# A change to a kernel

A Trainium2 kernel in raw Bass. Each change is traced through the code before it is run; then its result is given, and at the end why.

## The kernel

This version passes the check below. Parts that the changes do not touch are left out, as marked.

~~~python
from contextlib import ExitStack
import numpy as np
import concourse.bass as bass
from concourse import mybir
ALU = mybir.AluOpType
ACT = mybir.ActivationFunctionType
F32 = mybir.dt.float32
F32R = mybir.dt.float32r
P = 128
NB = 2
SEQ = 4096
D = 256
# ... lines 13 to 23 left out
NE = 16
# ... lines 25 to 28 left out
CH = GROUP // P
STEPS = SEQ // GROUP
MGROUP = 512
MT = MGROUP // P
# ... lines 33 to 38 left out
EW = KD * 2 * INTER + D
CAP = SEQ * NB + P
ROWS = NE * CAP + NE * P
TILES = NB * SEQ // P
BLOCKS = NB * SEQ * TOPK // P + NE
PAIRS = BLOCKS // 2
MAGIC = 12582912.0
KEPT = 13
RW = D + 2
U32 = mybir.dt.uint32
I32 = mybir.dt.int32
def build(nc, t, x2_dram, h_dram, h2_dram, par_dram, cs_dram, xs_dram, ys_dram, out):
    ctx = ExitStack()
    def sb(name, shape, dt=F32):
        return ctx.enter_context(nc.sbuf_tensor(name, shape, dt))
    taken = []
    def sem(name):
        taken.append(nc.alloc_semaphore(name=name))
        return taken[-1]
# ... lines 58 to 60 left out
            def _(sp):
                for semaphore, per_step in counts[0::3]:
                    sp.sem_inc(semaphore, per_step)
            @block.vector
            def _(dve):
                for semaphore, per_step in counts[1::3]:
                    dve.sem_inc(semaphore, per_step)
            @block.gpsimd
            def _(pool):
                for semaphore, per_step in counts[2::3]:
                    pool.sem_inc(semaphore, per_step)
# ... lines 72 to 76 left out
    with ctx:
        bank = [ctx.enter_context(nc.psum_tensor(f"bank{n}", [P, 512], F32)) for n in range(8)]
        mod = [sb(f"mod{b}", [P, 4, KD]) for b in range(NB)]
        gate_b_row = [sb(f"gb_row{b}", [P, D]) for b in range(NB)]
        ident = sb("ident", [P, P])
        minus_half = sb("minus_half", [P, MT])
        gate_ln = sb("gate_ln", [P, NB, 2, D])
        run = sb("run", [P, NE])
        sparse = ExitStack()
        expert_tiles = []
        def tables():
            expert_tiles.extend([sb("shared_hi", [P, EW], F32R), sb("shared_lo", [P, EW], F32R),
                                 sb("x2_kept", [P, KEPT * MT, D])])
            expert_tiles.extend(sparse.enter_context(nc.sbuf_tensor(name, shape, dt)) for name, shape, dt in (
                ("wh", [P, NE, EW], F32R), ("wl", [P, NE, EW], F32R), ("rows_at", [1, PAIRS, 2], I32),
                ("weights_at", [1, PAIRS, 2], I32)))
            return expert_tiles
# ... lines 94 to 96 left out
        sh, sl, x2, wh, wl, rows_at, weights_at = expert_tiles
# ... lines 98 to 104 left out
def stand_alone(eng, counter):
    eng.sem_inc(counter, 1)
def prepare_tokens(nc, sem, t, mod, gate_b_row, gate_ln, ident, minus_half, bank, win, wout, wglu, after, far, convw,
# ... lines 108 to 110 left out
    ALL = CHUNKS * H
    XBUF = 4
    with ExitStack() as ctx:
        def sb(name, shape, dt=F32):
            return ctx.enter_context(nc.sbuf_tensor(name, shape, dt))
        def two(name, shape, dt=F32):
# ... lines 117 to 124 left out
        raw = [sb(f"raw_w{n}", [P, cols]) for n, cols in enumerate((IN_COLS, IN_COLS, KI * D, KD * 2 * D))]
# ... lines 126 to 135 left out
        st = two("pst", [P, MT, 6])
# ... lines 137 to 142 left out
        sums = sb("sums", [P, PIECES, ALL // P, P], F32R)
# ... lines 144 to 149 left out
            sem("p_" + n) for n in ("cond_in", "wmod_in", "ident_in", "lnw_in", "silu_done", "wide_done", "cols_ps",
                                    "gates_ps", "mod_done", "half_done"))
# ... lines 152 to 154 left out
        hi_done = sem("pw_hi")
# ... lines 156 to 165 left out
        stored = [sem(f"p_stored{n}") for n in range(2)]
        link = sem("p_link")
# ... lines 168 to 184 left out
        consts = [(w_dt, "W_dt"), (rms, "rms_w"), (upto, "upto"), (after_raw, "after"), (far_raw, "far"), (convw, "conv_w"),
                  (convb, "conv_b"), (dtb, "dt_bias"), (negA, "A_log"), (dcol, "D_col"), (glub, "glu_b")] + route_consts
        CONSTS = 16 * len(consts)
        ones = route_consts[0][0]
# ... lines 189 to 191 left out
        with nc.Block() as block:
# ... lines 193 to 199 left out
                def store(n):
                    sp.wait_ge(hT_done, KD * (n + 1))
                    sp.dma_start(rows(h_dram[0], n).rearrange("s p k t -> p k s t"),
                                 hT[n % 2][:, :, :].rearrange("p k (s t) -> p k s t", t=GROUP)
                                 ).then_inc(stored[n % 2], 16)
# ... lines 205 to 345 left out
                def then_wait(ins):
                    links[0] += 1
                    ins.then_inc(link, 1)
                    dve.wait_ge(link, links[0])
# ... lines 350 to 461 left out
            def _(pool):
                pool.wait_ge(half_done, 1)
                for n in range(GROUPS):
                    pool.wait_ge(eps_done, n + 1)
                    pool.tensor_tensor(rs[n % 2][:, :], rs[n % 2][:, :], minus_half[:, :], ALU.pow
                                       ).then_inc(root_done, 1)
def mixer(nc, sem, prime, clear_semaphores, tables, t, mod, gate_b_row, gate_ln, ident, minus_half, bank, run, h_dram, h2_dram, par_dram,
          cs_dram, x2_dram, xs_dram):
    with ExitStack() as ctx:
        inner = ctx.enter_context(ExitStack())
        def sb(name, shape, dt=F32):
            return inner.enter_context(nc.sbuf_tensor(name, shape, dt))
        def both(name, shape, dt=F32):
            return [sb(f"{name}{b}", shape, dt) for b in range(NB)]
        def kept(name, shape, dt=F32):
            return ctx.enter_context(nc.sbuf_tensor(name, shape, dt, side="right"))
        def both_kept(name, shape, dt=F32):
            return [kept(f"{name}{b}", shape, dt) for b in range(NB)]
        counts = []
# ... lines 481 to 485 left out
        win = [sb(f"win_{h}", [P, KD, IN_COLS], F32R) for h in ("hi", "lo")]
        wout = [sb(f"wout_{h}", [P, KI, D], F32R) for h in ("hi", "lo")]
        wglu = [sb(f"wglu_{h}", [P, KD, 2 * D], F32R) for h in ("hi", "lo")]
        after = sb("after", [P, P], F32R)
# ... lines 490 to 494 left out
        ones = kept("ones", [P, P])
# ... lines 496 to 500 left out
        prepare_tokens(nc, sem, t, mod, gate_b_row, gate_ln, ident, minus_half, bank, win, wout, wglu, after, far,
                       convw, convb, skip_w, glub,
                       [(ones, "ones"), (earlier, "earlier"), (gatew, "gate_w"), (gateb, "gate_b"), (slot0, "slot0"),
                        (tail_of, "tail_of")], h_dram, par_dram, cs_dram)
# ... lines 505 to 511 stand in the diff
        hTh = both("hTh", [P, KD, GROUP], F32R)
        hTl = both("hTl", [P, KD, GROUP], F32R)
        zs = both("zs", [P, CH, DI])
        xc = both("xc", [P, MC, TAPS - 1 + GROUP])
# ... lines 516 to 533 left out
        h2 = [[kept(f"h2_{b}{p}", [P, KD, GROUP]) for p in range(2)] for b in range(NB)]
# ... lines 535 to 544 left out
        val = kept("val", [P, MT, NE])
# ... lines 546 to 549 left out
        with nc.Block() as block:
            @block.sync
            def _(sp):
                sp.dma_start(dec[0][0:EROWS, 0, :, :], t["minus_head"]).then_inc(set_in, 16)
            @block.scalar
            def _(act):
                act.wait_ge(set_in, 16)
                for c in range(CH):
                    act.activation(ends_i[c][:, :, :], dec[0][0:EROWS, 0, :, :], ACT.Copy)
            @block.gpsimd
            def _(pool):
                for b in range(NB):
                    pool.memset(state[b][:, :], 0.0)
                    pool.memset(xc[b][:, :, GROUP:GROUP + TAPS - 1], 0.0)
                pool.memset(best[:, :, :], 3.0e38)
                pool.memset(run[:, :], 0.0)
# ... lines 566 to 591 left out
        st_done = sems("st_done", CH)
# ... lines 593 to 607 left out
        tanh_done = sems("tanh_done", 1)
        ag_done = sems("ag_done", 1)
        y2_done = sems("y2_done", 1)
        y2T_ps = sems("y2T_ps", 1)
# ... lines 612 to 616 left out
        stored = sems("x2_stored", 16)
# ... lines 618 to 622 left out
        h2_done = sems("h2_done", 1)
        h2_stored = sems("h2_stored", 16)
# ... lines 625 to 627 left out
        rows_done = sems("rows_done", 1)
# ... lines 629 to 640 left out
        prime(counts)
        held_dve = sem("held_dve")
        held_pool = sem("held_pool")
# ... lines 644 to 650 stand in the diff
            return not isinstance(value, int) or value > 0
        def up_to(value, top):
            return min(value, top) if isinstance(value, int) else value
        def turn_x2(pe, b, g, p):
            pe.wait_ge(xn_done[b], g + 1)
            pe.wait_ge(yTl_done[1 - b], up_to(CH * (g + b) + 1, CH * (STEPS + 1)))
            pe.wait_ge(tanh2_done[b], g)
            xn = sg[b][:, :, :].rearrange("p k t -> p (k t)")
            for k in range(KD):
                for c in range(CH):
                    last = pe.transpose(Q(1 - b, 0)[:, k * GROUP + c * P:k * GROUP + (c + 1) * P],
                                        xn[:, c * D + k * P:c * D + (k + 1) * P], ident[:, :])
            last.then_inc(xT2_ps[b], 1)
        def logits(pe, b, g, p):
            pe.wait_ge(h2_done[b], g + 1)
            for c in range(CH):
                for k in range(KD):
                    last = pe.matmul(Q(1 - b, 0)[:, c * NE:(c + 1) * NE], h2[b][p][:, k, c * P:(c + 1) * P],
                                     gatew[:, k, :], start=(k == 0), stop=(k == KD - 1))
            last.then_inc(logit_ps[b], 1)
        def turn_rows(pe, b, g, p):
            pe.wait_ge(h2_done[b], g + 1)
            pe.wait_ge(st_done[b], up_to(CH * (g + 3), CH * (STEPS + 1)))
            pe.wait_ge(rows_done[b], g)
            if b == 1:
                pe.wait_ge(pos_read, g + 1)
            for c in range(CH):
                for k in range(KD):
# ... lines 679 to 690 stand in the diff
                pe.matmul(POS[:, (c + 1) * NE:MT * NE].rearrange("p (c e) -> p c e", e=NE), ones[:, :],
                          mask[:, c, :].unsqueeze(1).to_broadcast([P, MT - 1 - c, NE]),
                          start=False, stop=False, skip_group_check=True)
            pe.matmul(POS[:, 0:MT * NE].rearrange("p (c e) -> p c e", e=NE), ones[:, :],
                      run[:, :].unsqueeze(1).to_broadcast([P, MT, NE]),
                      start=False, stop=True, skip_group_check=True).then_inc(pos_ps, 1)
        def normalize(act, b, g, p):
            act.wait_ge(nmr_done[b], g + 1)
            xn = sg[b][:, :, :].rearrange("p k t -> p (k t)")
            for c in range(CH):
                last = act.activation(xn[:, c * D:(c + 1) * D], xr[b][:, c, :], ACT.Identity,
                                      bias=nmr[b][:, c:c + 1], scale=rs[b][:, c:c + 1])
            last.then_inc(xn_done[b], 1)
        def modulate(act, b, g, p):
            act.wait_ge(xT2_ps[b], g + 1)
            act.wait_ge(h2_stored[b], 16 * g)
            if above_zero(g - 1):
                act.wait_ge(rows_ps[b], g - 1)
            for k in range(KD):
                last = act.activation(h2[b][p][:, k, :], Q(1 - b, 0)[:, k * GROUP:(k + 1) * GROUP], ACT.Identity,
                                      bias=mod[b][:, 3, k:k + 1], scale=mod[b][:, 2, k:k + 1])
            last.then_inc(h2_done[b], 1)
        def score_tanh(act, b, g, p):
            act.wait_ge(logit_ps[b], g + 1)
            if above_zero(g - 1):
                act.wait_ge(placed_done, g - 1)
            act.activation(score[p][:, CH * b:CH * (b + 1), :].rearrange("p c e -> p (c e)"),
                           Q(1 - b, 0)[:, 0:CH * NE], ACT.Tanh, scale=0.5).then_inc(tanh2_done[b], 1)
        def copy_rows(act, b, g, p):
            act.wait_ge(rows_ps[b], g + 1)
            act.wait_ge(placed_done, g + 1)
            if g > 1:
                act.wait_ge(scattered[b], SENT * (g - 1))
            for k in range(TOPK):
                act.activation(rows[b][:, :, k, 0:D], Q(b, 3)[:, :].rearrange("p (c d) -> p c d", c=CH), ACT.Copy)
            act.activation(rows[b][:, :, :, D:RW], tail_of[:, CH * b:CH * (b + 1), :, :], ACT.Copy
                           ).then_inc(rows_done[b], 1)
        def shift_of_norm3(dve, b, g, p):
            dve.wait_ge(root3[b], g + 1)
            dve.scalar_tensor_tensor(nmr[b][:, :], mv[b][:, :, 0], -1.0, rs[b][:, :], ALU.mult, ALU.mult
                                     ).then_inc(nmr_done[b], 1)
        def choose(dve, g, p):
            n = [0]
            def then_wait(ins):
                n[0] += 1
                ins.then_inc(chosen_link, 1)
                dve.wait_ge(chosen_link, CHOSEN * g + n[0])
# ... lines 738 to 756 left out
            then_wait(dve.tensor_reduce(wsum[:, :], wsel[:, :, :], mybir.AxisListType.X, ALU.add))
            then_wait(dve.reciprocal(wsum[:, :], wsum[:, :]))
            then_wait(dve.scalar_tensor_tensor(wsel[:, :, :], wsel[:, :, :], ROUTE_SCALE,
                                               wsum[:, :].unsqueeze(2).to_broadcast([P, MT, NE]),
# ... lines 761 to 767 stand in the diff
            def then_wait(ins):
                n[0] += 1
                ins.then_inc(placed_link, 1)
                dve.wait_ge(placed_link, PLACED * g + n[0])
            dve.wait_ge(pos_read, g + 1)
            then_wait(dve.tensor_tensor(val[:, :, :], val[:, :, :], mask[:, :, :], ALU.mult))
# ... lines 774 to 795 left out
        def scatter(pool, b, g, p, part):
            if part.start == 0:
                pool.wait_ge(rows_done[b], g + 1)
# ... lines 799 to 805 left out
        def halves(eng, half):
            def step(i, p, chosen, sent, last=False):
                half((1, i), (0, i), (1, i - 1), soon=None if last else (0, i + 1), routed=(0, i - 1, 1 - p), chosen=(i - 2, p) if chosen else None,
                     copied=(1, i - 3, 1 - p) if sent else None, sent=(0, i - 3, 1 - p) if sent else None)
# ... lines 810 to 816 stand in the diff
            half((0, 2), (1, 1), (0, 1), soon=(1, 2))
            step(2, 0, False, False)
            step(3, 1, True, False)
            for i in range(4, STEPS):
# ... lines 821 to 827 stand in the diff
                sp.dma_start(xs_dram[NE * CAP:ROWS, :], t["pads"][NE * P:2 * NE * P, :]).then_inc(spare, 16)
                def step(dram, b, i):
                    return dram[b, bass.ds(i - 1, 1)].rearrange("o p c d -> p (o c) d")
                def load_h(b, i):
# ... lines 832 to 835 left out
                    sp.dma_start(hT[b][i % 2][:, :, :], step(h_dram[0], b, i)).then_inc(hT_in[b], 16)
# ... lines 837 to 844 left out
                def load_ends(b, i, c):
                    sp.wait_ge(dec_ps[1 - b], CH * (i - 1 + b) + c + 1)
                    ends = cs_dram[b, bass.ds(i - 1, 1), c].rearrange("o p h i -> (o p) h i")
# ... lines 848 to 851 left out
                def load_again(b, i):
                    sp.wait_ge(stored[b], 16 * i)
                    sp.wait_ge(xn_done[b], i)
                    sp.dma_start(xr[b][:, :, :], step(t["x"], b, i)).then_inc(xr_in[b], 16)
                def store(b, i):
                    sp.wait_ge(xo_done[b], i + 1)
                    sp.dma_start(step(x2_dram, b, i), xr[b][:, :, :]).then_inc(stored[b], 16)
# ... lines 859 to 865 stand in the diff
                        load_again(*second)
                    if first:
                        load_par(*first)
                        for c in range(CH):
# ... lines 870 to 878 stand in the diff
                def project_xbc(b, i, pair):
# ... lines 880 to 887 left out
                    if pair == 2:
                        pe.wait_ge(tanh_done[b], i)
# ... lines 890 to 998 left out
                def transpose_y2(b, i):
                    pe.wait_ge(y2_done[b], i + 1)
                    pe.wait_ge(tanh_done[b], i + 1)
                    for c in range(CH):
                        for k in range(KD):
# ... lines 1004 to 1016 stand in the diff
                        x_by_token(*second, 0)
# ... lines 1018 to 1025 stand in the diff
                        glu(*tail)
                    if second:
                        exponents(*second, 1)
                    if first:
                        project_xbc(*first, 0)
                    if second:
                        b_by_token(*second)
                    if tail:
# ... lines 1034 to 1039 stand in the diff
                        within(*second, 0)
                        from_state(*second, 1)
# ... lines 1042 to 1049 left out
                    if first:
                        project_z(*first, 0)
# ... lines 1052 to 1057 stand in the diff
                    act.wait_ge(hT_in[b], 16 * (i + 1))
                    act.wait_ge(z_ps[b], CH * i)
                    act.activation(hTh[b][:, :, :], hT[b][i % 2][:, :, :], ACT.Copy).then_inc(hTh_done[b], 1)
# ... lines 1061 to 1117 left out
                def split_y1(b, i):
                    act.wait_ge(y1_done[b], i + 1)
                    act.wait_ge(glu_ps[1 - b], i + b)
                    act.activation(y1h[:, :, :], y1[b][:, :, :], ACT.Copy).then_inc(y1h_done[b], 1)
                def halve_and_tanh(b, i):
# ... lines 1123 to 1127 left out
                                       bias=glub[:, m:m + 1], scale=0.5)
                    for m in range(KD):
# ... lines 1130 to 1136 stand in the diff
                    if routed:
                        normalize(act, *routed)
# ... lines 1139 to 1142 left out
                    if routed:
                        modulate(act, *routed)
                    if second:
                        silu_xbc(*second, 2)
# ... lines 1147 to 1156 stand in the diff
                        copy_b(*second)
                    if first:
                        copy_xbc(*first, 0)
# ... lines 1160 to 1178 left out
                    if first:
                        start_conv(*first, 2)
# ... lines 1181 to 1186 stand in the diff
                    n = MC * (TAPS - 1) * i
                    if pair == 0:
# ... lines 1189 to 1191 left out
                    for tap in range(TAPS - 1):
                        for m in (2 * pair, 2 * pair + 1):
                            if tap > 0:
                                dve.wait_ge(tap_done[b], n + (pair * (TAPS - 1) + tap - 1) * 2 + m % 2 + 1)
                            dve.scalar_tensor_tensor(cv[b][:, m, :], xc[b][:, m, tap:tap + GROUP],
                                                     convw[:, m, tap:tap + 1], cv[b][:, m, :],
                                                     ALU.mult, ALU.add).then_inc(tap_done[b], 1)
# ... lines 1199 to 1290 left out
                def norm3_aggr(b, i):
                    dve.wait_ge(ln3[b], 3 * i + 1)
                    stand_alone(dve, held_dve)
                    for c in range(CH):
                        last = dve.bn_aggr(mv[b][:, c, :], st[b][:, c, :])
# ... lines 1296 to 1302 stand in the diff
                        add_h(*tail)
                    if second:
# ... lines 1305 to 1307 left out
                    if second:
                        for c in range(CH):
                            times_dt(*second, c)
# ... lines 1311 to 1316 stand in the diff
                        gated(*tail)
                    if tail:
# ... lines 1319 to 1341 left out
                        norm3_aggr(*tail)
                    if first:
# ... lines 1344 to 1350 stand in the diff
                    pool.wait_ge(ln2[b], 3 * i + 3)
                    root(pool, rs[b][:, :], CH).then_inc(root2[b], 1)
# ... lines 1353 to 1355 left out
                def split_h(b, i):
                    pool.wait_ge(hTh_done[b], i + 1)
                    pool.wait_ge(z_ps[b], CH * i)
                    pool.tensor_tensor(hTl[b][:, :, :], hT[b][i % 2][:, :, :], hTh[b][:, :, :].bitcast(F32),
                                       ALU.subtract).then_inc(hTl_done[b], 1)
# ... lines 1361 to 1370 left out
                def split_y1(b, i):
                    pool.wait_ge(y1h_done[b], i + 1)
                    pool.wait_ge(y1_done[b], i + 1)
                    pool.tensor_tensor(y1l[:, :, :], y1[b][:, :, :], y1h[:, :, :].bitcast(F32),
                                       ALU.subtract).then_inc(y1l_done[b], 1)
                def shift_x(b, i):
                    pool.wait_ge(xr_in[b], 16 * (i + 1))
                    pool.tensor_tensor(xr[b][:, :, :], xr[b][:, :, :],
                                       gate_ln[:, b, 1, :].unsqueeze(1).to_broadcast([P, CH, D]),
                                       ALU.add).then_inc(xb_done[b], 1)
# ... lines 1381 to 1387 stand in the diff
                        root_norm3(pool, *routed)
                    if sent:
                        scatter(pool, *sent, slice(0, 2))
# ... lines 1391 to 1393 left out
                    if soon:
                        split_h(*soon)
                    if tail:
# ... lines 1397 to 1404 stand in the diff
                        root_norm2(*tail)
# ... lines 1406 to 1409 left out
                        root_y(*second, 1)
# ... lines 1411 to 1556 stand in the diff
                for b in range(NB):
                    pool.wait_ge(scattered[b], SENT * STEPS)
# ... lines 1559 to 1567 left out
def blocks(nc, sem, ident, bank, wh, wl, rows_at, weights_at, xs_dram, ys_dram, x2, x2_dram):
# ... lines 1569 to 1571 left out
    REASON = "the tables hold rows of the block list and offsets of the 16 experts, built from counts"
    with ExitStack() as ctx:
        def several(n, name, shape, dt=F32):
            return [ctx.enter_context(nc.sbuf_tensor(f"{name}{b}", shape, dt)) for b in range(n)]
# ... lines 1576 to 1597 left out
        with nc.Block() as block:
            @block.sync
            def _(sp):
                def row_of(u):
                    _, at = nc.values_load_multi_w_load_instructions(
                        rows_at[0:1, u, :], [mybir.EngineType.SP],
                        min_val=0, max_val=ROWS - P, skip_runtime_bounds_check_because=REASON)
# ... lines 1605 to 1621 left out
            def _(pe):
# ... lines 1623 to 1629 left out
                def up(u, n):
# ... lines 1631 to 1635 left out
                    for k in range(KD):
                        cols = bass.ds(at[u][n] + k * 2 * INTER, 2 * INTER)
# ... lines 1638 to 1649 left out
                def down(u):
# ... lines 1651 to 1654 left out
                    for n in range(2):
                        cols = bass.ds(at[u][n] + KD * 2 * INTER, D)
# ... lines 1657 to 1659 left out
                def bases(u):
                    _, offsets = nc.values_load_multi_w_load_instructions(
# ... lines 1662 to 1778 left out
def combine(nc, sem, gate_b_row, ident, bank, sh, sl, kept, h2_dram, x2_dram, ys_dram, out):
# ... lines 1780 to 1783 left out
    with ExitStack() as ctx:
        def several(n, name, shape, dt=F32):
            return [ctx.enter_context(nc.sbuf_tensor(f"{name}{b}", shape, dt)) for b in range(n)]
# ... lines 1787 to 1826 left out
                def store(g):
                    b, j = divmod(g, MSTEPS)
                    sp.wait_ge(o_done, 2 * (g + 1))
                    sp.dma_start(out[b, j * MGROUP:(j + 1) * MGROUP, :].rearrange("(c p) d -> p c d", p=P),
                                 x2[g]).then_inc(o_out, 16)
# ... lines 1832 to 1963 left out
    pads = np.zeros((2 * NE * P, RW), np.float32)
# ... lines 1965 to 2023 left out
    h2_dram = nc.dram_tensor("h2_dram", (NB, STEPS, P, KD, GROUP), F32, kind="Internal").ap()
    xs_dram = nc.dram_tensor("xs_dram", (ROWS, RW), F32, kind="Internal").ap()
# ... lines 2026 to 2029 left out
~~~

## The check

Each version is built for the chip and then run in the instruction-level simulator with its race detector on. The run must end, and the outputs must be finite and agree with the reference within bounds. A version can fail by a data race, a semaphore race, a deadlock, NaN or inf, wrong values, a read of memory that it has not written, or a refusal by the build. The simulator fills memory that was never written with NaN and refuses most reads of bytes that still belong to an earlier tile.

## Change 1, to the kernel above

~~~diff
--- before.py
+++ after.py
@@ -505,7 +505,7 @@
         clear_semaphores()
         par = both("par", [P, PARS, CH, H])
         xr = both_kept("xr", [P, CH, D])
-        st = both("st", [P, CH, 6])
+        st = both_kept("st", [P, CH, 6])
         mv = both_kept("mv", [P, CH, 2])
         rs = both_kept("rs", [P, CH])
         hT = [[sb(f"hT_{b}{p}", [P, KD, GROUP]) for p in range(2)] for b in range(NB)]
@@ -644,7 +644,26 @@
         scattered = [sem(f"scattered{b}") for b in range(NB)]
         spare = sem("spare")
         SENT = 16 * CH * TOPK
-        EARLY = 5
+        inner.close()
+        sh, sl, kept_x2, wh, wl, rows_at, weights_at = tables()
+        RAW = 11
+        EARLY = 4
+        early_raws_in = sem("p_early_raws_in")
+        N = STEPS
+        small = {name: sb("p_" + name, shape, dt) for name, shape, dt in (
+            ("first", [P, 3], F32), ("pad0", [P, NE], F32), ("padded", [P, NE], F32), ("sums0", [P, NE], F32),
+            ("sums1", [P, NE], F32), ("under", [P, 3, NE], F32), ("below", [P, 3, NE], F32), ("expert", [P, 3], F32),
+            ("past", [P, 3], F32), ("cols", [P, 2, 3], F32), ("pad_at", [1, NE], I32))}
+        first, pad0, padded, sums0, sums1, under, below, expert, past, cols, pad_at = small.values()
+        sums = (sums0, sums1)
+        room = kept_x2[:, :, :].rearrange("p n d -> p (n d)")
+        raw = [room[:, r * EW:(r + 1) * EW] for r in range(RAW)]
+        pads = room[:, RAW * EW:RAW * EW + NE * RW].rearrange("p (e r) -> p e r", r=RW)
+        first_raws_in, last_raws_in, pads_in = sem("p_first_raws_in"), sem("p_last_raws_in"), sem("p_pads_in")
+        hi_done, lo_done, consts, run_done, count_ps, pad_done, cols_done, rows_ready, link, padding = (
+            sem("p_" + n) for n in ("hi_done", "lo_done", "consts", "run_done", "count_ps", "pad_done", "cols_done",
+                                    "rows_ready", "link2", "padding"))
+        REASON = "the table holds the first free row of each expert, built from counts"
         def Q(b, n):
             return bank[4 * b + n]
         def above_zero(value):
@@ -679,12 +698,17 @@
                     last = pe.transpose(Q(b, 3)[:, c * D + k * P:c * D + (k + 1) * P],
                                         h2[b][p][:, k, c * P:(c + 1) * P], ident[:, :])
             last.then_inc(rows_ps[b], 1)
+        def place_bank(g):
+            return Q(0, 2) if g >= STEPS - 1 else Q(1, 3)
         def positions(pe, g, p):
             pe.wait_ge(mask_set, g + 1)
             pe.wait_ge(placed_done, g)
-            pe.wait_ge(rows_done[1], g)
-            pe.wait_ge(st_done[1], up_to(CH * (g + 2), CH * (STEPS + 1)))
-            POS = Q(1, 3)
+            if g >= STEPS - 1:
+                pe.wait_ge(tanh_done[0], STEPS + 1)
+            else:
+                pe.wait_ge(rows_done[1], g)
+                pe.wait_ge(st_done[1], up_to(CH * (g + 2), CH * (STEPS + 1)))
+            POS = place_bank(g)
             pe.matmul(POS[:, 0:MT * NE], earlier[:, :], mask[:, :, :].rearrange("p c e -> p (c e)"),
                       start=True, stop=False, skip_group_check=True)
             for c in range(MT - 1):
@@ -761,7 +785,7 @@
                                                ALU.mult, ALU.mult))
         def read_positions(dve, g, p):
             dve.wait_ge(pos_ps, g + 1)
-            dve.tensor_tensor(val[:, :, :], Q(1, 3)[:, 0:MT * NE].rearrange("p (c e) -> p c e", e=NE),
+            dve.tensor_tensor(val[:, :, :], place_bank(g)[:, 0:MT * NE].rearrange("p (c e) -> p c e", e=NE),
                               slot0[:, :, :], ALU.add).then_inc(pos_read, 1)
         def assign(dve, g, p):
             n = [0]
@@ -810,7 +834,8 @@
                 half(None if last else (0, i + 1), (1, i), (0, i), soon=None if last else (1, i + 1),
                      routed=(1, i - 1, 1 - p),
                      placed=(i - 2, p) if chosen else None, copied=(0, i - 2, p) if chosen else None,
-                     sent=(1, i - 3, 1 - p) if sent else None, late=(0, i - 2, p) if last else None)
+                     sent=(1, i - 3, 1 - p) if sent else None, late=(0, i - 2, p) if last else None,
+                     picked=(i - 1, 1 - p) if last else None)
             half(None, None, None, soon=(0, 1))
             half((0, 1), None, None, soon=(1, 1))
             half((1, 1), (0, 1), None, soon=(0, 2))
@@ -821,7 +846,7 @@
                 step(i, i % 2, True, True)
             n = STEPS
             step(n, 0, True, True, True)
-            half(None, None, (1, n), routed=(0, n, 0), chosen=(n - 1, 1), early=(1, n - 2, 0))
+            half(None, None, (1, n), routed=(0, n, 0), located=(n - 1, 1))
         with nc.Block() as block:
             @block.sync
             def _(sp):
@@ -859,7 +884,7 @@
                 def store_h2(b, g, p):
                     sp.wait_ge(h2_done[b], g + 1)
                     sp.dma_start(step(h2_dram, b, g), h2[b][p][:, :, :]).then_inc(h2_stored[b], 16)
-                def half(first, second, tail, soon=None, routed=None, chosen=None, placed=None, copied=None, sent=None, early=None, late=None):
+                def half(first, second, tail, soon=None, routed=None, chosen=None, placed=None, copied=None, sent=None, late=None, picked=None, located=None):
                     if soon:
                         load_h(*soon)
                     if second:
@@ -870,9 +895,42 @@
                             load_ends(*first, c)
                     if routed:
                         store_h2(*routed)
-                    if tail:
+                    if tail and not located:
                         store(*tail)
                 halves(sp, half)
+                def load_raw(r):
+                    if r < EARLY:
+                        sp.dma_start(raw[r], t["experts"][r]).then_inc(early_raws_in, 16)
+                    elif r < RAW:
+                        sp.dma_start(raw[r], t["experts"][r]).then_inc(first_raws_in, 16)
+                    else:
+                        sp.wait_ge(lo_done, r - RAW + 1)
+                        sp.dma_start(raw[r % RAW], t["experts"][r]).then_inc(last_raws_in, 16)
+                for r in range(EARLY):
+                    load_raw(r)
+                sp.wait_ge(y2T_ps[1], N + 1)
+                for tile, name in ((first, "block_first"), (pad0, "pad0")):
+                    sp.dma_start(tile[:, :], t[name]).then_inc(consts, 16)
+                for r in range(EARLY, RAW):
+                    load_raw(r)
+                sp.dma_start(pads[:, :, :], t["pads"][0:NE * P, :].rearrange("(e p) r -> p e r", p=P)).then_inc(pads_in, 16)
+                store(1, N)
+                sp.wait_ge(h2_done[1], N + 1)
+                sp.dma_start(h2_dram[1, N - 1:N].rearrange("o p c d -> p (o c) d"), h2[1][0][:, :, :]
+                             ).then_inc(h2_stored[1], 16)
+                for r in range(RAW, NE + 1):
+                    load_raw(r)
+                sp.wait_ge(pads_in, 16)
+                sp.wait_ge(pad_done, 1)
+                _, pad_rows = nc.values_load_multi_w_load_instructions(
+                    pad_at[0:1, :], [mybir.EngineType.SP],
+                    min_val=0, max_val=NE * CAP - P, skip_runtime_bounds_check_because=REASON)
+                for e in range(NE):
+                    sp.dma_start(xs_dram[bass.ds(pad_rows[e], P), :], pads[:, e, :]).then_inc(padding, 16)
+                for b in range(NB):
+                    sp.wait_ge(stored[b], 16 * (N + 1))
+                    sp.wait_ge(h2_stored[b], 16 * (N + 1))
+                sp.wait_ge(padding, 16 * NE)
                 sp.wait_ge(spare, 16)
             @block.tensor
             def _(pe):
@@ -1004,13 +1062,15 @@
                             last = pe.transpose(Q(b, 1)[:, c * D + k * P:c * D + (k + 1) * P],
                                                 y1[b][:, k, c * P:(c + 1) * P], ident[:, :])
                     last.then_inc(y2T_ps[b], 1)
-                def half(first, second, tail, soon=None, routed=None, chosen=None, placed=None, copied=None, sent=None, early=None, late=None):
+                def half(first, second, tail, soon=None, routed=None, chosen=None, placed=None, copied=None, sent=None, late=None, picked=None, located=None):
                     if second:
                         project_z(*second, 1)
                     if tail:
                         project_out(*tail)
                     if second:
                         exponents(*second, 0)
+                    if located:
+                        positions(pe, *located)
                     if routed:
                         turn_x2(pe, *routed)
                     if second:
@@ -1018,8 +1078,8 @@
                         x_by_token(*second, 1)
                     if tail:
                         state_add(*tail, 1)
-                    if early:
-                        turn_rows(pe, *early)
+                    if located:
+                        turn_rows(pe, 1, STEPS - 2, 0)
                     if routed:
                         logits(pe, *routed)
                     if tail:
@@ -1034,6 +1094,8 @@
                         transpose_y2(*tail)
                     if copied:
                         turn_rows(pe, *copied)
+                    if located:
+                        turn_rows(pe, 0, STEPS - 1, 1)
                     if second:
                         from_state(*second, 0)
                         state_add(*second, 0)
@@ -1052,6 +1114,20 @@
                     if second:
                         transpose_y(*second, 1)
                 halves(pe, half)
+                turn_rows(pe, 1, N - 1, 1)
+                turn_x2(pe, 1, N, 0)
+                logits(pe, 1, N, 0)
+                positions(pe, N, 0)
+                turn_rows(pe, 0, N, 0)
+                pe.wait_ge(run_done, 1)
+                pe.matmul(bank[4][:, 0:NE], ones[:, :], run[:, :], start=True, stop=True).then_inc(count_ps, 1)
+                turn_rows(pe, 1, N, 0)
+                pe.wait_ge(cols_done, 1)
+                for n in range(2):
+                    for j in range(3):
+                        last = pe.matmul(bank[5 + n][0:1, j * P:(j + 1) * P], cols[:, n, j:j + 1], ident[:, :],
+                                         start=True, stop=True)
+                last.then_inc(rows_ready, 1)
             @block.scalar
             def _(act):
                 def split_h(b, i):
@@ -1130,7 +1206,7 @@
                         last = act.activation(sg[b][:, m, :], Q(b, 2)[:, m * GROUP:(m + 1) * GROUP], ACT.Tanh,
                                               bias=glub[:, KD + m:KD + m + 1], scale=0.5)
                     last.then_inc(tanh_done[b], 1)
-                def half(first, second, tail, soon=None, routed=None, chosen=None, placed=None, copied=None, sent=None, early=None, late=None):
+                def half(first, second, tail, soon=None, routed=None, chosen=None, placed=None, copied=None, sent=None, late=None, picked=None, located=None):
                     if second:
                         silu_z(*second, 1)
                         silu_xbc(*second, 1)
@@ -1147,10 +1223,12 @@
                         decays(*second, 0)
                     if routed:
                         score_tanh(act, *routed)
-                    if early:
-                        copy_rows(act, *early)
+                    if located:
+                        copy_rows(act, 1, STEPS - 2, 0)
                     if tail:
                         halve_and_tanh(*tail)
+                    if located:
+                        copy_rows(act, 0, STEPS - 1, 1)
                     if second:
                         decays(*second, 1)
                     if second:
@@ -1181,6 +1259,25 @@
                         silu_xbc(*first, 0)
                         silu_z(*first, 0)
                 halves(act, half)
+                def high(r):
+                    if r < EARLY:
+                        act.wait_ge(early_raws_in, 16 * EARLY)
+                    elif r < RAW:
+                        act.wait_ge(first_raws_in, 16 * (RAW - EARLY))
+                    else:
+                        act.wait_ge(last_raws_in, 16 * (NE + 1 - RAW))
+                    act.activation(wh[:, r, :] if r < NE else sh[:, :], raw[r % RAW], ACT.Copy).then_inc(hi_done, 1)
+                normalize(act, 1, N, 0)
+                copy_rows(act, 1, N - 1, 1)
+                modulate(act, 1, N, 0)
+                score_tanh(act, 1, N, 0)
+                for r in range(0, 6):
+                    high(r)
+                copy_rows(act, 0, N, 0)
+                high(6)
+                copy_rows(act, 1, N, 0)
+                for r in range(7, NE + 1):
+                    high(r)
             @block.vector
             def _(dve):
                 def conv(b, i, pair):
@@ -1296,7 +1393,7 @@
                     last.then_inc(ln3[b], 1)
                     dve.wait_ge(ln3[b], 3 * i + 2)
                     dve.tensor_scalar(rs[b][:, :], mv[b][:, :, 1], EPS, None, ALU.add).then_inc(ln3[b], 1)
-                def half(first, second, tail, soon=None, routed=None, chosen=None, placed=None, copied=None, sent=None, early=None, late=None):
+                def half(first, second, tail, soon=None, routed=None, chosen=None, placed=None, copied=None, sent=None, late=None, picked=None, located=None):
                     if routed:
                         shift_of_norm3(dve, *routed)
                     if tail:
@@ -1311,6 +1408,9 @@
                             times_end(*second, c)
                     if chosen:
                         choose(dve, *chosen)
+                    if located:
+                        read_positions(dve, *located)
+                        assign(dve, *located)
                     if placed:
                         assign(dve, *placed)
                     if tail:
@@ -1344,7 +1444,53 @@
                         conv(*first, 1)
                     if chosen:
                         read_positions(dve, *chosen)
+                    if picked:
+                        choose(dve, *picked)
                 halves(dve, half)
+                links = [0]
+                def then_wait(ins):
+                    links[0] += 1
+                    ins.then_inc(link, 1)
+                    dve.wait_ge(link, links[0])
+                def low(r):
+                    hi, lo = (wh[:, r, :], wl[:, r, :]) if r < NE else (sh[:, :], sl[:, :])
+                    dve.wait_ge(hi_done, r + 1)
+                    dve.tensor_tensor(lo, raw[r % RAW], hi.bitcast(F32), ALU.subtract).then_inc(lo_done, 1)
+                shift_of_norm3(dve, 1, N, 0)
+                choose(dve, N, 0)
+                read_positions(dve, N, 0)
+                assign(dve, N, 0)
+                stand_alone(dve, run_done)
+                dve.wait_ge(consts, 32)
+                dve.wait_ge(count_ps, 1)
+                counts = bank[4][:, 0:NE]
+                dve.tensor_tensor(pad_at[0:1, :], counts[0:1, :], pad0[0:1, :], ALU.add).then_inc(pad_done, 1)
+                then_wait(dve.tensor_scalar(padded[:, :], counts, 1.0 / P, 127.0 / 256.0, ALU.mult, ALU.add))
+                then_wait(dve.tensor_scalar(padded[:, :], padded[:, :], MAGIC, None, ALU.add))
+                then_wait(dve.tensor_scalar(sums[0][:, :], padded[:, :], MAGIC, float(P), ALU.subtract, ALU.mult))
+                for n, step in enumerate((1, 2, 4, 8)):
+                    src, dst = sums[n % 2], sums[(n + 1) % 2]
+                    dve.tensor_copy(dst[:, 0:step], src[:, 0:step])
+                    then_wait(dve.tensor_tensor(dst[:, step:NE], src[:, step:NE], src[:, 0:NE - step], ALU.add))
+                ends = sums[0][:, :].unsqueeze(1).to_broadcast([P, 3, NE])
+                then_wait(dve.tensor_tensor(under[:, :, :], ends, first[:, :].unsqueeze(2).to_broadcast([P, 3, NE]),
+                                            ALU.is_le))
+                then_wait(dve.tensor_tensor(below[:, :, :], under[:, :, :], ends, ALU.mult))
+                then_wait(dve.tensor_reduce(expert[:, :], under[:, :, :], mybir.AxisListType.X, ALU.add))
+                then_wait(dve.tensor_reduce(past[:, :], below[:, :, :], mybir.AxisListType.X, ALU.max))
+                then_wait(dve.tensor_tensor(past[:, :], first[:, :], past[:, :], ALU.subtract))
+                then_wait(dve.scalar_tensor_tensor(cols[:, 0, :], expert[:, :], float(CAP), past[:, :],
+                                                   ALU.mult, ALU.add))
+                dve.tensor_scalar(cols[:, 1, :], expert[:, :], float(NE - 1), float(EW), ALU.min, ALU.mult
+                                  ).then_inc(cols_done, 1)
+                for r in range(5):
+                    low(r)
+                dve.wait_ge(rows_ready, 1)
+                row = [bank[5 + n][0:1, 0:BLOCKS].rearrange("o (u n) -> o u n", n=2) for n in range(2)]
+                dve.tensor_copy(rows_at[0:1, :, :], row[0])
+                dve.tensor_copy(weights_at[0:1, :, :], row[1])
+                for r in range(5, NE + 1):
+                    low(r)
             @block.gpsimd
             def _(pool):
                 def root_norm2(b, i):
@@ -1381,7 +1527,7 @@
                 def after_new_state(b, i):
                     pool.wait_ge(st_done[b], CH * i + 2)
                     stand_alone(pool, held_pool)
-                def half(first, second, tail, soon=None, routed=None, chosen=None, placed=None, copied=None, sent=None, early=None, late=None):
+                def half(first, second, tail, soon=None, routed=None, chosen=None, placed=None, copied=None, sent=None, late=None, picked=None, located=None):
                     if tail:
                         decay_state(*tail, 1)
                     if routed:
@@ -1397,8 +1543,9 @@
                         shift_x(*tail)
                     if sent:
                         scatter(pool, *sent, slice(2, 8))
-                    if early:
-                        scatter(pool, *early, slice(0, EARLY))
+                    if located:
+                        scatter(pool, 1, STEPS - 2, 0, slice(0, 8))
+                        scatter(pool, 0, STEPS - 1, 1, slice(0, 4))
                     if second:
                         decay_state(*second, 0)
                     if tail:
@@ -1411,146 +1558,8 @@
                     if late:
                         scatter(pool, *late, slice(0, 8))
                 halves(pool, half)
-        inner.close()
-        sh, sl, kept_x2, wh, wl, rows_at, weights_at = tables()
-        RAW = 11
-        N = STEPS
-        small = {name: sb("p_" + name, shape, dt) for name, shape, dt in (
-            ("first", [P, 3], F32), ("pad0", [P, NE], F32), ("padded", [P, NE], F32), ("sums0", [P, NE], F32),
-            ("sums1", [P, NE], F32), ("under", [P, 3, NE], F32), ("below", [P, 3, NE], F32), ("expert", [P, 3], F32),
-            ("past", [P, 3], F32), ("cols", [P, 2, 3], F32), ("pad_at", [1, NE], I32))}
-        first, pad0, padded, sums0, sums1, under, below, expert, past, cols, pad_at = small.values()
-        sums = (sums0, sums1)
-        room = kept_x2[:, :, :].rearrange("p n d -> p (n d)")
-        raw = [room[:, r * EW:(r + 1) * EW] for r in range(RAW)]
-        pads = room[:, RAW * EW:RAW * EW + NE * RW].rearrange("p (e r) -> p e r", r=RW)
-        first_raws_in, last_raws_in, pads_in = sem("p_first_raws_in"), sem("p_last_raws_in"), sem("p_pads_in")
-        hi_done, lo_done, consts, run_done, count_ps, pad_done, cols_done, rows_ready, link, padding = (
-            sem("p_" + n) for n in ("hi_done", "lo_done", "consts", "run_done", "count_ps", "pad_done", "cols_done",
-                                    "rows_ready", "link2", "padding"))
-        REASON = "the table holds the first free row of each expert, built from counts"
-        with nc.Block() as block:
-            @block.sync
-            def _(sp):
-                def load_raw(r):
-                    if r < RAW:
-                        sp.dma_start(raw[r], t["experts"][r]).then_inc(first_raws_in, 16)
-                    else:
-                        sp.wait_ge(lo_done, r - RAW + 1)
-                        sp.dma_start(raw[r % RAW], t["experts"][r]).then_inc(last_raws_in, 16)
-                for tile, name in ((first, "block_first"), (pad0, "pad0")):
-                    sp.dma_start(tile[:, :], t[name]).then_inc(consts, 16)
-                for r in range(RAW):
-                    load_raw(r)
-                sp.dma_start(pads[:, :, :], t["pads"][0:NE * P, :].rearrange("(e p) r -> p e r", p=P)).then_inc(pads_in, 16)
-                sp.wait_ge(h2_done[1], N + 1)
-                sp.dma_start(h2_dram[1, N - 1:N].rearrange("o p c d -> p (o c) d"), h2[1][0][:, :, :]
-                             ).then_inc(h2_stored[1], 16)
-                for r in range(RAW, NE + 1):
-                    load_raw(r)
-                sp.wait_ge(pads_in, 16)
-                sp.wait_ge(pad_done, 1)
-                _, pad_rows = nc.values_load_multi_w_load_instructions(
-                    pad_at[0:1, :], [mybir.EngineType.SP],
-                    min_val=0, max_val=NE * CAP - P, skip_runtime_bounds_check_because=REASON)
-                for e in range(NE):
-                    sp.dma_start(xs_dram[bass.ds(pad_rows[e], P), :], pads[:, e, :]).then_inc(padding, 16)
-                for b in range(NB):
-                    sp.wait_ge(stored[b], 16 * (N + 1))
-                    sp.wait_ge(h2_stored[b], 16 * (N + 1))
-                sp.wait_ge(padding, 16 * NE)
-            @block.scalar
-            def _(act):
-                def high(r):
-                    if r < RAW:
-                        act.wait_ge(first_raws_in, 16 * RAW)
-                    else:
-                        act.wait_ge(last_raws_in, 16 * (NE + 1 - RAW))
-                    act.activation(wh[:, r, :] if r < NE else sh[:, :], raw[r % RAW], ACT.Copy).then_inc(hi_done, 1)
-                normalize(act, 1, N, 0)
-                copy_rows(act, 0, N - 1, 1)
-                modulate(act, 1, N, 0)
-                score_tanh(act, 1, N, 0)
-                copy_rows(act, 1, N - 1, 1)
-                for r in range(0, 6):
-                    high(r)
-                copy_rows(act, 0, N, 0)
-                for r in range(6, RAW):
-                    high(r)
-                copy_rows(act, 1, N, 0)
-                for r in range(RAW, NE + 1):
-                    high(r)
-            @block.tensor
-            def _(pe):
-                turn_rows(pe, 0, N - 1, 1)
-                turn_x2(pe, 1, N, 0)
-                logits(pe, 1, N, 0)
-                turn_rows(pe, 1, N - 1, 1)
-                positions(pe, N, 0)
-                turn_rows(pe, 0, N, 0)
-                pe.wait_ge(run_done, 1)
-                pe.matmul(bank[4][:, 0:NE], ones[:, :], run[:, :], start=True, stop=True).then_inc(count_ps, 1)
-                turn_rows(pe, 1, N, 0)
-                pe.wait_ge(cols_done, 1)
-                for n in range(2):
-                    for j in range(3):
-                        last = pe.matmul(bank[5 + n][0:1, j * P:(j + 1) * P], cols[:, n, j:j + 1], ident[:, :],
-                                         start=True, stop=True)
-                last.then_inc(rows_ready, 1)
-            @block.vector
-            def _(dve):
-                links = [0]
-                def then_wait(ins):
-                    links[0] += 1
-                    ins.then_inc(link, 1)
-                    dve.wait_ge(link, links[0])
-                def low(r):
-                    hi, lo = (wh[:, r, :], wl[:, r, :]) if r < NE else (sh[:, :], sl[:, :])
-                    dve.wait_ge(hi_done, r + 1)
-                    dve.tensor_tensor(lo, raw[r % RAW], hi.bitcast(F32), ALU.subtract).then_inc(lo_done, 1)
-                shift_of_norm3(dve, 1, N, 0)
-                assign(dve, N - 1, 1)
-                choose(dve, N, 0)
-                for r in range(0, 3):
-                    low(r)
-                read_positions(dve, N, 0)
-                assign(dve, N, 0)
-                stand_alone(dve, run_done)
-                dve.wait_ge(consts, 32)
-                dve.wait_ge(count_ps, 1)
-                counts = bank[4][:, 0:NE]
-                dve.tensor_tensor(pad_at[0:1, :], counts[0:1, :], pad0[0:1, :], ALU.add).then_inc(pad_done, 1)
-                then_wait(dve.tensor_scalar(padded[:, :], counts, 1.0 / P, 127.0 / 256.0, ALU.mult, ALU.add))
-                then_wait(dve.tensor_scalar(padded[:, :], padded[:, :], MAGIC, None, ALU.add))
-                then_wait(dve.tensor_scalar(sums[0][:, :], padded[:, :], MAGIC, float(P), ALU.subtract, ALU.mult))
-                for n, step in enumerate((1, 2, 4, 8)):
-                    src, dst = sums[n % 2], sums[(n + 1) % 2]
-                    dve.tensor_copy(dst[:, 0:step], src[:, 0:step])
-                    then_wait(dve.tensor_tensor(dst[:, step:NE], src[:, step:NE], src[:, 0:NE - step], ALU.add))
-                ends = sums[0][:, :].unsqueeze(1).to_broadcast([P, 3, NE])
-                then_wait(dve.tensor_tensor(under[:, :, :], ends, first[:, :].unsqueeze(2).to_broadcast([P, 3, NE]),
-                                            ALU.is_le))
-                then_wait(dve.tensor_tensor(below[:, :, :], under[:, :, :], ends, ALU.mult))
-                then_wait(dve.tensor_reduce(expert[:, :], under[:, :, :], mybir.AxisListType.X, ALU.add))
-                then_wait(dve.tensor_reduce(past[:, :], below[:, :, :], mybir.AxisListType.X, ALU.max))
-                then_wait(dve.tensor_tensor(past[:, :], first[:, :], past[:, :], ALU.subtract))
-                then_wait(dve.scalar_tensor_tensor(cols[:, 0, :], expert[:, :], float(CAP), past[:, :],
-                                                   ALU.mult, ALU.add))
-                dve.tensor_scalar(cols[:, 1, :], expert[:, :], float(NE - 1), float(EW), ALU.min, ALU.mult
-                                  ).then_inc(cols_done, 1)
-                for r in range(3, 8):
-                    low(r)
-                dve.wait_ge(rows_ready, 1)
-                row = [bank[5 + n][0:1, 0:BLOCKS].rearrange("o (u n) -> o u n", n=2) for n in range(2)]
-                dve.tensor_copy(rows_at[0:1, :, :], row[0])
-                dve.tensor_copy(weights_at[0:1, :, :], row[1])
-                for r in range(8, NE + 1):
-                    low(r)
-            @block.gpsimd
-            def _(pool):
                 root_norm3(pool, 1, N, 0)
-                scatter(pool, 1, N - 2, 0, slice(EARLY, 8))
-                scatter(pool, 0, N - 1, 1, slice(0, 8))
+                scatter(pool, 0, N - 1, 1, slice(4, 8))
                 scatter(pool, 1, N - 1, 1, slice(0, 8))
                 scatter(pool, 0, N, 0, slice(0, 8))
                 scatter(pool, 1, N, 0, slice(0, 8))
~~~

### Trace

1. Hunks in order.
- `st` moves from `both` to `both_kept`.
- `inner.close()`, `tables()`, the small tiles and the `p_` semaphores move ahead of the main block. `EARLY` becomes 4 and `early_raws_in` is new.
- `place_bank` puts POS in Q(0,2) for g >= STEPS-1, and the waits of `positions` split accordingly.
- `halves` gains `picked` and `located` and loses `early`.
- SP: the raw, pad and store work joins the main block, with a wait on `y2T_ps[1]`.
- PE, ACT, DVE and Pool: the second block's code follows `halves`. `positions`, `read_positions` and `assign` of group 15 stand under `located` in the last half, as do `turn_rows`/`copy_rows`/`scatter` of (1,14) and (0,15).

2. Sizes. CH = 2 gives GROUP = 256 and STEPS = 16. `slice(0, 8)` covers CH*TOPK, so TOPK = 4. INTER is not printed; EW = 768 (INTER = 128) fits the room: 11*768 + 16*258 = 12576 of 13*4*256 = 13312 floats. Then `shared_hi` and `shared_lo` take 6144 bytes, `x2_kept` 53248, and `wh` and `wl` 49152 each. The only growth is `st` on the kept side, 2*48 bytes.

3. The block boundary between mixer and tables is gone, so the tables lie over inner tensors still in use. Does any write arrive early? Raws 0..3 cover 6144 + 4*3072 = 18432 bytes of the inner area. `win` is its first printed tensor pair. If IN_COLS is near 1280 (MC = 6 plus DI = 512), the two `win` tiles cover 20480 bytes. Four raws then stay inside and five would not.

4. When are raws 0..3 issued? SP's last half runs `store_h2(0,16)`, which waits `h2_done[0]` >= 17. That comes from `modulate(0,16)`, behind `xT2_ps[0]` from PE's `turn_x2(0,16)`. The last `project_z(*second, 1)`, for (1,16), is in the half before it. The Trainium skill's TensorE page states that matmuls start and complete in program order, so the `win` reads are over. Closed, given that layout.

5. Raws 4..10, `first`, `pad0` and `pads` wait `y2T_ps[1]` >= 17, which is `transpose_y2(1,16)`. Ahead of it on PE stand `glu(1,16)`, `state_add` and `turn_rows(1,14)`. The latter waits `st_done[1]` >= 34, so the state work has ended. `y2_done[1]` and `tanh_done[1]` cover the gating on DVE and ACT. What still runs for the tail after that: norm statistics into `st`, then `mv`, `rs`, `xr` and `sg`. `st` is what the first hunk makes kept; `mv`, `rs` and `xr` already were, and `sg` was already written by `normalize` after the old close.

6. `wh` writes: `high(0)` follows `normalize(1,16)`, which waits `nmr_done[1]`. That follows `root3[1]`, issued by Pool after its halves, and DVE's halves. `score_tanh(1,16)` puts it behind PE as well. Closed.

7. PSUM for `positions(15)`: Q(0,2) is free after `tanh_done[0]` >= 17, from `halve_and_tanh(0,16)` in the preceding half. `project_xbc` pair 2 waits on the same semaphore, so the tanh is this bank's last reader. There is no (0,17). `positions(16)` reuses the bank after `placed_done` >= 16, so `read_positions(15)` is over. `start=True` sets the accumulation bits afresh.

8. Does `choose(15)` as `picked` overwrite a live mask? In that half DVE runs `assign(14)` as `placed` first, and `read_positions(14)` waited `pos_ps`. The mask is no longer read. The scores come from `score_tanh(1,15)` in the same half. `positions(15)` needs `mask_set` 16 and `placed_done` 15, both from that earlier half. No cycle.

9. Dropped wait: `positions(15)` no longer waits `rows_done[1]` >= 15. `copy_rows(1,14)` reads `tail_of`, which has no parity index. If `assign` writes `tail_of`, then `assign(15)` must follow `copy_rows(1,14)`, and PE issues `turn_rows(1,14)` after `positions(15)`. Previously the bank wait implied that order. Whether `assign` waits `rows_done` itself stands in lines 774 to 795, which are left out, as are any writes of `tail_of`. This stays open; no printed line shows a race.

10. If `assign(15)` does wait for `copy_rows(1,14)`, can it stall? That copy needs `turn_rows(1,14)`, hence `st_done[1]` 34. The line that issues the last state update on its engine is not printed (1305 to 1307 or 1319 to 1341). Ahead of `assign` it is harmless; behind it a cycle forms. Also undecided by printed lines. The other inputs, `normalize(0,16)` and `logits(0,16)`, need `shift_of_norm3(0,16)` and, for `logits`, `add_h(1,16)` through `split_y1(1,16)` on ACT; DVE issues both earlier.

11. `turn_rows(0,15)` follows `transpose_y2(1,16)` on PE. `copy_rows(0,15)` follows `halve_and_tanh(1,16)` on ACT and needs `placed_done` 16. `gated(1,16)` follows `assign(15)` on DVE. The chain assign, tanh, gated, transpose, rows, copy is acyclic. Pool's `scatter(0,15,0..4)` waits `rows_done[0]` 16 ahead of `root_norm2(1,16)`, which none of these need, because norm 2 reads the transposed result.

12. Scatter counts: (1,14) is sent whole in the last half; (0,15) is sent as 0..4 and 4..8. `copy_rows(1,15)` needs SENT*14 on `scattered[1]`, met by (1,14). `copy_rows(0,16)` needs SENT*15, met by the 4..8 part. No unit is sent twice.

13. After the halves: `turn_rows(1,15)` waits `pos_read` 16 and `rows_done[1]` 15. `copy_rows(1,15)` precedes `modulate(1,16)`, and PE likewise has the rows ahead of `turn_x2`. bank[4] is Q(1,0), last read by `score_tanh(0,16)`, which is before `run_done`. bank[5] and bank[6] are written after `cols_done`, past the norm reads on DVE.

14. Raw semaphores: 64 for r < 4, 112 for 4..10, 96 for the last six. Each wait is for the full sum on its own semaphore. Reload 11 waits `lo_done` 1. `store(1,16)` is skipped in the half by `tail and not located` and issued later. All five `half` signatures take the new names. Group numbers are Python ints, so `g >= STEPS - 1` is well defined.

15. Weighing: the riskiest new accesses are the raw loads over inner tensors, closed by `store_h2`'s `h2_done[0]` wait and by `sp.wait_ge(y2T_ps[1], N + 1)`. The open points are the `tail_of` order and the place of the last state update. Either fault (B or D) would need unseen lines. The forecast is a pass with moderate confidence.

Verdict before the run: it passes the check (chance of passing: 62 in 100).

### Result

The version passed the check. It also gave the right result on a Trainium2 chip.

## Why change 1 passed

A near version read memory that it had not written, or went out of bounds:

~~~text
RuntimeError: Attempt to read data for sbuf tensor wl (id: 152) accessed memory that's potentially conflicting with
  - bg1 (line 473, 
~~~

From that version to this one:

~~~diff
--- before.py
+++ after.py
@@ -1484,5 +1484,5 @@
                 dve.tensor_scalar(cols[:, 1, :], expert[:, :], float(NE - 1), float(EW), ALU.min, ALU.mult
                                   ).then_inc(cols_done, 1)
-                for r in range(3, 8):
+                for r in range(5):
                     low(r)
                 dve.wait_ge(rows_ready, 1)
@@ -1490,5 +1490,5 @@
                 dve.tensor_copy(rows_at[0:1, :, :], row[0])
                 dve.tensor_copy(weights_at[0:1, :, :], row[1])
-                for r in range(8, NE + 1):
+                for r in range(5, NE + 1):
                     low(r)
             @block.gpsimd
~~~

The version holds because every slot of the tables is still filled after the second block was merged. The removed DVE code ran `for r in range(0, 3):`, then `range(3, 8)`, then `range(8, NE + 1)`: 3 + 5 + 9 = 17 calls of `low`. The new DVE code has no early loop of three, so `for r in range(5):` and `for r in range(5, NE + 1):` must cover all: 5 + 12 = 17, r = 0 to 16.

The near version kept `range(3, 8)` and `range(8, NE + 1)`, 14 calls from r = 3. `wl[:, 0, :]` to `wl[:, 2, :]` then had no writer, though `tables()` had laid `wl` over released inner tensors. The message names a read of `wl` against `bg1`, likely one of those released tensors; the reader is likely in `blocks`, not named in the printed part. The deciding rule is the checker's: most reads of bytes that still belong to an earlier tile are refused, this one included.

The near version would not stop earlier: reloads wait for `lo_done` of at most 16 - 11 + 1 = 6, and 14 increments reach it.

On a chip the three experts' low parts would be leftover bytes (not run).

The trace in hindsight. The forecast was right, but the trace never counted the `low` loops; step 14 reached `lo_done` 1 and left it there. The count that matters is r = 0 to 16, 5 + 12 calls, with none missing.

The recounts agree: 12576 of 13312 floats, 18432 bytes for `shared_hi`, `shared_lo` and four raws, `st_done[1]` 34, and 64, 112 and 96 on the raw semaphores.

Step 3 rested on a guessed IN_COLS and on the layout of left-out tensors. Steps 9 and 10 rested on left-out lines. The simulator run found neither the `tail_of` race nor the cycle over the last state update; the chip run gave the right result. Steps 4 to 6 close the early writes into released space on printed waits, given that layout.

To carry over. When loops that fill a table are moved, merged or split, list the indices each new loop covers and check that together they cover every slot read later; a semaphore count that is still reached does not show it.
